# A change to a kernel

A Trainium2 kernel in raw Bass for eight cores. Each change is traced through the code before it is run; then its result is given, and at the end why.

## The inputs

From the reference program:

~~~python
kernel_name = 'mk_decoder_preln_d1_seqx_r8_33bf95'
~~~

The reference program's inputs, by name, type and shape, before any split over the cores:

~~~text
x: float32 [16, 56, 256]
ctx_2048: float32 [16, 1500, 256]
L0_attn_W_Q: float32 [16, 256, 128]
L0_attn_W_K: float32 [16, 256, 128]
L0_attn_W_V: float32 [16, 256, 128]
L0_attn_W_O: float32 [16, 128, 256]
L0_attn_b_Q: float32 [16, 128]
L0_attn_b_K: float32 [16, 128]
L0_attn_b_V: float32 [16, 128]
L0_attn_b_O: float32 [256]
L0_xattn_ln_w: float32 [256]
L0_xattn_ln_b: float32 [256]
L0_xattn_wq: float32 [2048, 256]
L0_xattn_wq_scale: float32 []
L0_xattn_q_in_scale: float32 [256]
L0_xattn_wqx: float32 [2048, 256]
L0_xattn_wqx_scale: float32 []
L0_xattn_qx_in_scale: float32 [256]
L0_xattn_wk: float32 [1024, 256]
L0_xattn_wk_scale: float32 []
L0_xattn_k_in_scale: float32 [256]
L0_xattn_wv: float32 [1024, 256]
L0_xattn_wv_scale: float32 []
L0_xattn_v_in_scale: float32 [256]
L0_xattn_w_kv_x: float32 [2048, 256]
L0_xattn_qln_w: float32 [128]
L0_xattn_qln_b: float32 [128]
L0_xattn_kln_w: float32 [128]
L0_xattn_kln_b: float32 [128]
L0_xattn_qxln_w: float32 [128]
L0_xattn_qxln_b: float32 [128]
L0_xattn_kxln_w: float32 [128]
L0_xattn_kxln_b: float32 [128]
L0_xattn_wproj: float32 [256, 4096]
L0_xattn_proj_w_scale: float32 []
L0_xattn_proj_in_scale: float32 []
L0_xattn_proj_smooth: float32 [4096]
L0_ffn_norm_w: float32 [256]
L0_ffn_gate_w: float32 [16, 256]
L0_ffn_gate_b: float32 [16]
L0_ffn_w1: float32 [16, 512, 256]
L0_ffn_b1: float32 [16, 512]
L0_ffn_w2: float32 [16, 256, 256]
L0_ffn_b2: float32 [16, 256]
~~~

## The kernel

This version passes the check below. Parts that the changes do not touch are left out, as marked.

~~~python
from collections import namedtuple
from contextlib import ExitStack
import numpy as np
import concourse.bass as bass
from concourse import mybir
F32 = mybir.dt.float32
F32R = mybir.dt.float32r
BF16 = mybir.dt.bfloat16
U16 = mybir.dt.uint16
ALU = mybir.AluOpType
ACT = mybir.ActivationFunctionType
AX_X = mybir.AxisListType.X
AX_XY = mybir.AxisListType.XY
NCORES = 8
B_ALL, S, C = 16, 56, 256
B = B_ALL // NCORES
SC = 1500
NH, G, D = 16, 8, 128
HPG = NH // G
KC = C // 128
# ... lines 21 to 24 left out
TT_C, NT_C = 125, 12
E, I, TOPK = 16, 256, 4
# ... lines 27 to 33 left out
V_QLW, V_QLB, V_KLW, V_KLB, V_QXLW, V_QXLB, V_KXLW, V_KXLB = 14, 15, 16, 17, 18, 19, 20, 21
# ... lines 35 to 42 left out
NA, NX = len(ATTN_CHUNKS), len(X_CHUNKS)
# ... lines 44 to 47 left out
KT_D = 2 * TT_C
ND = SC // KT_D
NLOAD = B * ND
UNITS_N = 4
NU = NLOAD * UNITS_N
NROW = G * NT_C
QN = HPG * S
QR = 128
NM = NH * S // QR
NCHUNK = B * NM
NW = 4
R1, R1_RAW, EARLY = 8, 10, 2
NSLOT, PC = 4, 3
def wait(eng, sem, n):
    if n > 0:
        eng.wait_ge(sem, n)
class Chain:
    def __init__(self, sem):
        self.eng, self.sem, self.n = None, sem, 0
    def on(self, eng):
        self.eng = eng
# ... lines 69 to 73 left out
def quantise(dve, link, out, y, work, m):
# ... lines 75 to 83 left out
    for done in k.w1_lo_done:
        wait(sp, done, e - R1_RAW + 1)
    sp.dma_start(k.w1_raw[e % R1_RAW], k.d_w1[e]).then_inc(k.w1_loaded[e % R1_RAW], 16)
def w1_upper(act, k, e):
    act.wait_ge(k.w1_loaded[e % R1_RAW], 16 * (e // R1_RAW + 1))
    act.activation(k.w1_hi[e % len(k.w1_hi)], k.w1_raw[e % R1_RAW], ACT.Copy).then_inc(k.w1_hi_done, 1)
def w1_lower(eng, k, e, kc):
    eng.wait_ge(k.w1_hi_done, e + 1)
    hi, lo = k.w1_hi[e % len(k.w1_hi)], k.w1_lo[e % len(k.w1_lo)]
    eng.tensor_tensor(lo[:, kc, :], k.w1_raw[e % R1_RAW][:, kc, :], hi[:, kc, :].bitcast(F32),
                      ALU.subtract).then_inc(k.w1_lo_done[kc], 1)
class KeyUnits:
# ... lines 96 to 98 left out
    def at(u):
        n, part = divmod(u, UNITS_N)
# ... lines 101 to 104 left out
    def split(self, n):
        at = slice(n % ND * KT_D, (n % ND + 1) * KT_D)
# ... lines 107 to 113 left out
    def split_hi(self, act, n):
        k = self.k
        act.wait_ge(k.cT_loaded[n % 3], 16 * (n // 3 + 1))
        act.activation(self.split(n)[0], self.stage(n), ACT.Copy).then_inc(k.cT_hi_done, 1)
    def square(self, act, u):
# ... lines 119 to 121 left out
        act.activation(k.sq[u % 4], k.p_keys[u % 2][0:TT_C], ACT.Square, scale=float(D) ** -0.5).then_inc(k.k_squared, 1)
    def split_lo(self, pool, n):
        k = self.k
        hi, lo = self.split(n)
        pool.wait_ge(k.cT_hi_done, n + 1)
        pool.tensor_tensor(lo, self.stage(n), hi.bitcast(F32), ALU.subtract).then_inc(k.cT_lo_done, 1)
# ... lines 128 to 142 left out
    def project(self, pe, u):
        k = self.k
        n, b, t0, half, tile = self.at(u)
        pe.wait_ge(k.cT_lo_done, n + 1)
        if u < UNITS_N:
            pe.wait_ge(k.wk_lo_done, half + 1)
        wait(pe, k.k_squared, u - 1)
        hi, lo = k.cT_hi[b], k.cT_lo[b]
        terms = [(x, w, kc) for kc in range(KC) for x, w in ((hi, k.wk_hi), (hi, k.wk_lo), (lo, k.wk_hi))]
        for i, (x, w, kc) in enumerate(terms):
            ins = pe.matmul(k.p_keys[u % 2][0:TT_C].rearrange("p g e -> p (g e)"), x[:, kc, t0:t0 + TT_C],
                            w[:, kc, half * CH:(half + 1) * CH], start=i == 0, stop=i == len(terms) - 1)
        ins.then_inc(k.k_projected, 1)
    def turn_rows(self, pe, b):
        k = self.k
        pe.wait_ge(k.wk_turn_read, HC)
        pe.wait_ge(k.k_powed, ND * (b + 1))
        pe.transpose(k.p_aux[0:NROW, 0:TT_C], k.krs[:, b, :], k.ident[0:TT_C, 0:TT_C]).then_inc(k.rows_turned, 1)
    def read_rows(self, act, b):
        k = self.k
        act.wait_ge(k.rows_turned, b + 1)
        act.activation(k.rows[:, b, :], k.p_aux[0:NROW, 0:TT_C], ACT.Copy).then_inc(k.rows_read, 1)
    def store_rows(self, sp, b):
        k = self.k
        sp.wait_ge(k.rows_read, b + 1)
        sp.dma_start(k.d_rows[b * G:(b + 1) * G, :].rearrange("g (t p) -> (g t) p", p=TT_C), k.rows[:, b, :]).then_inc(k.rows_stored[b], 16)
    def load_deviations(self, sp, i):
# ... lines 170 to 174 left out
        while row < QR:
            g, at = divmod(QR * m + row, QN)
            n = min(QN - at, QR - row)
            sp.dma_start(k.inv_dev(i)[row:row + n, :], k.d_rows[b * G + g:b * G + g + 1, :].to_broadcast([n, SC])).then_inc(k.dev_loaded[i % 2], 16)
# ... lines 179 to 184 left out
def row_deviation(dve, link, k, ve, var, scale=None):
# ... lines 186 to 208 left out
def in_order(steps):
    return [(name, n) for time, name, n in sorted(steps, key=lambda step: step[0])]
# ... lines 211 to 214 left out
A_UNIT_PARTS = ((16, 1.2, 12.0), (12, 12.0, 22.0))
A_POWER_LAG = 1.0
A_CONTEXT, A_SCALES = {"key_centre": (-2.0, 1.3), "key_hi": (-1.5, 1.4), "key_lo": (-1.4, 1.45)}, 6.4
# ... lines 218 to 222 left out
def spread(*parts):
    return [first + (last - first) * i / count for count, first, last in parts for i in range(count)]
def unit_steps(first, times, lags, power_lag):
    steps = []
    for u, at in enumerate(times, first):
# ... lines 228 to 231 left out
def attention_order():
    steps = [(-3, "turn_x", 0), (A_SCALES, "scales", 0)] + [(time, name, n) for name, times in A_CONTEXT.items() for n, time in enumerate(times)]
    times = spread(*A_UNIT_PARTS)
# ... lines 235 to 244 left out
def attention_phase(nc, k):
    order = attention_order()
    keys = KeyUnits(k)
    with ExitStack() as ctx:
# ... lines 249 to 277 left out
        scored, masked, maxed, signed = sig("scored"), sig("masked"), sig("maxed"), sig("signed")
        exped, inverted, weighed = sig("exped"), sig("inverted"), sig("weighed")
        mixed, mixed_read, summed, added = sig("mixed"), sig("mixed_read"), sig("summed"), k.attended
# ... lines 281 to 287 left out
        def sync(sp):
# ... lines 289 to 303 left out
            sp.dma_start(bo[:], k.d_bo.to_broadcast([T2, C])).then_inc(loaded, 16)
# ... lines 305 to 312 left out
        def scalar(act):
            act.wait_ge(sel_done, 1)
            act.activation(sel, sel_rows[:].unsqueeze(2).to_broadcast([T2, NA, T2]), ACT.Copy).then_inc(sel_ready, 1)
            for step, n in order:
                if step == "turn_x":
                    act.wait_ge(x_turned, 1)
                    act.activation(xT[:], k.tp[:, 0:KC, :], ACT.Copy).then_inc(x_copied, 1)
                if step == "key_hi":
                    act.wait_ge(wk_centred, n + 1)
                    act.activation(wk_half(k.wk_hi, n), wk_half(wk_raw, n), ACT.Copy).then_inc(wk_hi_done, 1)
                if step == "ctx_hi":
                    keys.split_hi(act, n)
                if step == "copy":
# ... lines 326 to 328 left out
                    act.activation(biased[i % 2], k.pj[n % 2], ACT.Copy).then_inc(biased_done, 1)
                if step == "values":
                    act.wait_ge(k.projected, n + 1)
                    wait(act, mixed, n // 3 - 1)
                    act.activation(k.v[n // 3 % 2][:].rearrange("p h e -> p (h e)"), k.pj[n % 2], ACT.Copy).then_inc(v_done, 1)
                if step == "turn_read":
                    j, r = divmod(n, 3)
                    act.wait_ge(turned, turn_use["turn", n] + 1)
                    wait(act, scored, j - 1)
                    act.activation((k.qT, k.kTs)[r][j % 2][:], k.tp, ACT.Copy).then_inc(turned_read, 1)
# ... lines 339 to 347 left out
                if step == "turn_w_read":
                    act.wait_ge(turned, turn_use["turn_w", n] + 1)
                    wait(act, mixed, n)
                    act.activation(k.aT[:], k.tp[0:T2], ACT.Copy).then_inc(turned_read, 1)
                if step == "mix_read":
                    act.wait_ge(mixed, n + 1)
                    wait(act, summed, n)
                    act.activation(zT[:], k.pz, ACT.Copy).then_inc(mixed_read, 1)
                if step == "k_square":
                    keys.square(act, n)
                if step == "keys_turn_read":
# ... lines 359 to 361 left out
                    act.activation(k.wkT[:, 2 * n:2 * n + 2], k.p_aux.rearrange("p (g k c) -> p g k c", g=2, k=KC), ACT.Copy,
                                   scale=k.vec[:, V_KXLW:V_KXLW + 1]).then_inc(wk_turn_read, 1)
# ... lines 364 to 395 left out
        def vector(dve):
# ... lines 397 to 402 left out
            dve.tensor_tensor(b_r[LO_ROW:], b_raw[LO_ROW:], b_r[LO_ROW:].bitcast(F32), ALU.subtract).then_inc(b_ready, 1)
            for step, n in order:
                if step == "key_centre":
# ... lines 406 to 409 left out
                    dve.tensor_tensor(heads, heads, w_mean[:].unsqueeze(3).to_broadcast([128, KC, HC, D]),
                                      ALU.subtract).then_inc(wk_centred, 1)
                if step == "key_lo":
                    dve.wait_ge(wk_hi_done, n + 1)
                    dve.tensor_tensor(wk_half(k.wk_lo, n), wk_half(wk_raw, n), wk_half(k.wk_hi, n).bitcast(F32),
                                      ALU.subtract).then_inc(k.wk_lo_done, 1)
# ... lines 416 to 438 left out
                if step == "mask":
                    s = n % 2
                    dve.wait_ge(scored, n + 1)
# ... lines 442 to 462 left out
        def tensor(pe):
            for step, n in order:
# ... lines 465 to 493 left out
                if step == "score":
                    pe.wait_ge(turned_read, turn_use["turn", 3 * n + 1] + 1)
# ... lines 496 to 498 left out
                    ins.then_inc(scored, 1)
# ... lines 500 to 505 left out
                if step == "mix":
# ... lines 507 to 511 left out
                    ins.then_inc(mixed, 1)
# ... lines 513 to 531 left out
X_HEAD_LAGS = {"score": 2.4, "greatest": 2.9, "exp": 3.1, "sum": 3.1, "weigh": 3.2, "turn_w": 3.8, "turn_w_read": 3.9, "mix": 4.4, "smooth": 5.0, "quantise": 5.9}
X_QUERY_LAGS = {"stats": 0.1, "power": 0.9, "apply": 1.6, "turn": 2.2, "turn_read": 2.3}
X_SPLIT_LAGS = {"query": 3.3, "query_hi": 3.8, "query_lo": 4.0}
# ... lines 535 to 537 left out
X_PART_LAGS = {"ctx_hi": -1.9, "ctx_lo": -1.8}
X_PARTS, X_PART_LOADS = 11, {4: (11,)}
X_TURN = -7.6
X_ROWS_AT = (-NX, 5 * NX)
X_ROWS = {"rows_turn": 1.4, "rows_read": 1.7}
def cross_order():
    steps = [(-NX, "norm_x", 0), (X_TURN, "turn_x", 0)]
    sources = []
    for c, (kind, j) in enumerate(X_CHUNKS):
        if kind not in sources:
            sources += [kind]
            steps += [(c + lag, name, len(sources) - 1) for name, lag in X_SOURCE_LAGS.items()]
        steps += [(c, "project", c)]
        steps += [(c + X_VALUES, "values", c)] if kind == "v" else [(c + lag, name, c) for name, lag in (X_QUERY_LAGS if kind == "x" else X_CHUNK_LAGS).items()]
# ... lines 552 to 558 stand in the diff
    steps += unit_steps(first, times, X_UNIT_LAGS, X_POWER_LAG)
    for n in range(first // UNITS_N, NLOAD):
        steps += [(times[UNITS_N * n - first] + lag, name, n) for name, lag in X_PART_LAGS.items()]
    steps += [(at + lag, name, b) for b, at in enumerate(X_ROWS_AT) for name, lag in X_ROWS.items()]
    return in_order(steps)
def cross_phase(nc, k):
    order = cross_order()
    keys = KeyUnits(k)
    with ExitStack() as ctx:
# ... lines 568 to 573 left out
        xn = sb("xn", [T2, C])
# ... lines 575 to 590 left out
        scored, biased, exped, smoothed = sig("scored"), sig("biased"), sig("exped"), sig("smoothed")
        inverted, weighed, mixed = sig("inverted"), sig("weighed"), sig("mixed")
# ... lines 593 to 615 left out
        def scalar(act):
            for step, n in order:
# ... lines 618 to 635 left out
                if step == "values":
                    half = X_CHUNKS[n][1]
                    act.wait_ge(projected, NA + n + 1)
                    act.activation(k.v[half][:].rearrange("p h e -> p (h e)"), k.pj[n % 2], ACT.Copy).then_inc(v_done, 1)
                if step == "apply":
                    i = norm_n[n]
                    act.wait_ge(shifted_mean, i + 1)
                    if i >= 2:
                        old = [c for c in norm_n if norm_n[c] == i - 2][0]
                        act.wait_ge(turned, turn_use["turn", old] + 1)
                    for h in range(HC):
                        ins = act.activation(k.tok[i % 2][:, h * D:(h + 1) * D], k.pj[n % 2][:, h * D:(h + 1) * D], ACT.Identity,
                                             scale=hrs[:, i % 2, h:h + 1], bias=hsh[:, i % 2, h:h + 1])
                    ins.then_inc(tok_done, 1)
                if step == "turn_read":
                    kind, j = X_CHUNKS[n]
                    ln = X_LN[kind]
                    act.wait_ge(turned, turn_use["turn", n] + 1)
                    src = k.tp
                    if kind == "q":
                        wait(act, scored, j - 1)
# ... lines 657 to 664 left out
                if step == "query_hi":
                    act.wait_ge(q_made, n + 1)
                    act.activation(k.q_hi[:, :, :, n * QN:(n + 1) * QN], q_at(n), ACT.Copy).then_inc(q_hi_done, 1)
# ... lines 668 to 679 left out
                if step == "turn_w_read":
                    act.wait_ge(turned, turn_use["turn_w", n] + 1)
                    wait(act, mixed, n)
                    act.activation(k.aT[:], k.tp[0:T2], ACT.Copy).then_inc(turned_read, 1)
                if step == "smooth":
                    act.wait_ge(mixed, n + 1)
# ... lines 686 to 711 left out
        def vector(dve):
            link = k.in_turn.on(dve)
            for step, n in order:
# ... lines 715 to 717 left out
                if step == "source_q":
                    dve.wait_ge(xy_done, n + 1)
                    quantise(dve, link, xq[:, X_SOURCE[sources[n]]], xy[:, n], xw[:], xm[:]).then_inc(xq_rounded, 1)
# ... lines 721 to 733 left out
                if step == "query_lo":
                    dve.wait_ge(q_hi_done, n + 1)
                    dve.tensor_tensor(k.q_lo[:, :, :, n * QN:(n + 1) * QN], q_at(n), k.q_hi[:, :, :, n * QN:(n + 1) * QN].bitcast(F32),
                                      ALU.subtract).then_inc(k.q_lo_done, 1)
# ... lines 738 to 740 left out
                if step == "greatest":
                    s = n % 2
                    dve.wait_ge(scored, n + 1)
# ... lines 744 to 750 left out
                if step == "quantise":
# ... lines 752 to 754 left out
                    quantise(dve, link, k.core[:, hs, :], y[n % 2][:], yw[:], ym[:]).then_inc(quantised, 1)
                if step == "k_sums":
                    keys.sums(dve, n)
        def tensor(pe):
            for step, n in order:
# ... lines 760 to 787 left out
                if step == "query":
                    before = order[:order.index((step, n))]
                    wait(pe, k.q_lo_done, n - 1)
                    wait(pe, k.rows_read, sum(s == "rows_turn" for s, _ in before))
# ... lines 792 to 796 left out
                    if n % 2 == 0:
                        pe.wait_ge(turned_read, turn_use["turn", chunk_of["x", n // 2]] + 1)
                        for b in range(B):
                            for m in range(NM):
                                if n // 2 * 2 * QN < QR * (m + 1) <= (n // 2 + 1) * 2 * QN:
                                    at = b * NM + m
# ... lines 803 to 810 left out
                if step == "rows_turn":
                    before = order[:order.index((step, n))]
                    wait(pe, k.q_lo_done, sum(s == "query" for s, _ in before))
                    keys.turn_rows(pe, n)
                if step == "score":
                    pe.wait_ge(turned_read, turn_use["turn", chunk_of["q", n]] + 1)
# ... lines 817 to 822 left out
                    ins.then_inc(scored, 1)
# ... lines 824 to 829 left out
                if step == "mix":
# ... lines 831 to 833 left out
                    for h in range(HC):
                        ins = pe.matmul(k.pz[:, h, :], k.v[n // 2][:, HC // HPG * (n % 2) + h // HPG, :], k.aT[:, h, :],
                                        start=True, stop=True)
                    ins.then_inc(mixed, 1)
                if step == "k_project":
                    keys.project(pe, n)
        return Phase(sync, scalar, gpsimd, vector, tensor)
GROUPS = ((0, 1), (2, 3), (4, 5, 6), (7, 8, 9), (10, 11), (12, 13))
SLOT_OF = (0, 1, 2, 3, 0, 1, 2, 3, 1, 2, 0, 1, 2, 3)
GROUP_OF = {i: n for n, group in enumerate(GROUPS) for i in group}
# ... lines 844 to 861 stand in the diff
            return ctx.enter_context(nc.sbuf_tensor(f"c_{name}", shape, dt))
        def sig(name):
            return k.sig(f"c_{name}")
        k.early_at = -(-nc.sbuf_base // 32) * 32
        c_hi, c_lo = sb("c_hi", [TT_C, NT_C, C], F32R), sb("c_lo", [TT_C, NT_C, C], F32R)
        P = [sb(f"P{j}", [QR, SC]) for j in range(2)]
        wv = sb("wv", [128, KC, G * D])
        UT = sb("UT", [128, KC, NM * QR])
        k.early_end = nc.sbuf_base
        mx, ebias = sb("mx", [QR, 2]), sb("ebias", [QR, 2])
        esum, rsum = sb("esum", [QR, 4]), sb("rsum", [QR, 4])
        y, ym, yw = (sb(name, [128, HC * QN], BF16) for name in ("y", "ym", "yw"))
        stage = k.stageT + [sb(f"stage{j}", [128, CH]) for j in range(ND - 3)]
        again = [buffer[:, 0:KC * KT_D].rearrange("p (k t) -> p k t", k=KC) for buffer in stage]
# ... lines 876 to 887 stand in the diff
        p_out = k.banks[:, 2, :]
        p_proj = k.banks[0:T2, 3, 0:C]
        wv_loaded, c_hi_done, c_lo_done = sig("wv_loaded"), sig("c_hi_done"), sig("c_lo_done")
        c_loaded = k.c_loaded
        scored, weighted, biased, exped, summed = k.scored, sig("weighted"), sig("biased"), sig("exped"), sig("summed")
        scaled, p_turned, PT_hi_done, PT_lo_done, mixed = sig("scaled"), sig("p_turned"), sig("PT_hi_done"), sig("PT_lo_done"), k.mixed
        UT_done, out_done, smoothed, quantised = sig("UT_done"), k.out_done, sig("smoothed"), sig("quantised")
        stage_loaded, again_hi_done = [sig(f"stage_loaded{j}") for j in range(ND)], sig("again_hi_done")
        again_lo_done = [sig("again_lo_done_pool"), sig("again_lo_done_dve")]
        p_hi_done, p_lo_done = sig("p_hi_done"), [sig("p_lo_done_pool"), sig("p_lo_done_dve")]
        p_used, projected, added = sig("p_used"), sig("projected"), sig("added")
        k.projected_out = added
        def scores(i):
            first = 0 if i in (1, 3) else 3
            return k.banks[:, first:first + 3, 0:SC // 3]
        def p_hi(c):
# ... lines 904 to 911 stand in the diff
        def slots(n):
            places = [SLOT_OF[i] for i in GROUPS[n]]
            return slice(min(places), max(places) + 1)
        def turned_at(i, r):
            return turn_banks[(3 * i + r) % 2]
        def mixed_at(n, kc):
            return mix_banks[kc][:, 0:len(GROUPS[n]) * QR]
        def out_at(n):
            return p_out[:, 0:len(GROUP_HEADS[n]) * QN]
        def heads_of(n):
            first = HPG * GROUP_HEADS[n][0]
            return slice(first, first + HPG * len(GROUP_HEADS[n])), GROUPS[n][0] // NM
        def again_lo(eng, j):
# ... lines 925 to 930 stand in the diff
                sp.dma_start(k.stageC[p % 2], k.d_ctx[p // NPC, :, PC * (p % NPC):PC * (p % NPC + 1), :]).then_inc(c_loaded[p % 2], 16)
            def load_again(j):
                sp.dma_start(again[j], k.d_ctxT[1, :, :, j * KT_D:(j + 1) * KT_D].rearrange("k p t -> p k t")).then_inc(stage_loaded[j], 16)
            def load_deviations(i):
                wait(sp, weighted, i - 1 if i >= 4 else 0)
                keys.load_deviations(sp, i)
            sp.wait_ge(k.q_lo_done, G)
# ... lines 938 to 944 left out
            for j in range(ND):
# ... lines 946 to 957 left out
            for i in range(12, NCHUNK):
                load_deviations(i)
            for c in range(NP):
                if c < NPW:
                    sp.wait_ge(again_lo_done[c % 2], c // 2 + 1)
                if c >= NPW:
                    done, n = p_lo_done[c % 2], (c - NPW) // 2 + 1
                    sp.wait_ge(done, n)
                sp.dma_start(p_w[c % NPW], k.d_proj_w[:, CW * c:CW * (c + 1), :]).then_inc(stage_loaded[c % NPW], 16)
            sp.wait_ge(c_lo_done, B * NPC)
            for e in range(EARLY):
                load_w1(sp, k, e)
# ... lines 970 to 993 stand in the diff
                act.activation(k.PT_hi[0:TT_C, SLOT_OF[i], 4 * r:4 * r + 4, :], turned_at(i, r), ACT.Copy).then_inc(PT_hi_done, 1)
            def mixture(n):
                act.wait_ge(mixed, MIX_STEPS * (n + 1))
                order = sorted(GROUPS[n], key=lambda i: SLOT_OF[i])
                for kc in range(KC):
                    at = 0
                    while at < len(order):
                        run = 1
                        while at + run < len(order) and order[at + run] == order[at] + run:
                            run += 1
                        first = order[at] % NM
                        ins = act.activation(UT[:, kc, first * QR:(first + run) * QR], mixed_at(n, kc)[:, at * QR:(at + run) * QR], ACT.Copy)
                        at += run
                ins.then_inc(UT_done, 1)
            def projection_hi(c):
                act.wait_ge(stage_loaded[c % NPW], 16 * (c // NPW + 2))
                if c == 0:
# ... lines 1011 to 1065 stand in the diff
            link = k.in_turn.on(dve)
            dve.wait_ge(k.q_lo_done, G)
# ... lines 1068 to 1075 stand in the diff
                wait(dve, p_turned, 3 * (i - 1))
                dve.tensor_tensor_reduce(P[i % 2][:].rearrange("p (a t) -> p a t", a=3), scores(i),
                                         k.inv_dev(i).rearrange("p (a t) -> p a t", a=3), 1.0, NEG, ALU.mult, ALU.max,
                                         mx[:, one]).then_inc(weighted, 1)
                dve.wait_ge(weighted, i + 1)
                link(dve.tensor_scalar(mx[:, one], mx[:, one], offset, None, ALU.add))
# ... lines 1082 to 1094 stand in the diff
                                  ALU.subtract).then_inc(PT_lo_done, 1)
            def quantised_output(n):
                hs, b = heads_of(n)
                count = hs.stop - hs.start
                size = count * S
                dve.wait_ge(out_done, n + 1)
                wait(dve, quantised, n)
                rsm = k.rsm[:, NH + hs.start:NH + hs.stop].unsqueeze(2).to_broadcast([128, count, S])
                dve.tensor_tensor(y[:, 0:size].rearrange("p (h s) -> p h s", h=count), out_at(n).rearrange("p (h s) -> p h s", h=count),
                                  rsm, ALU.mult).then_inc(smoothed, 1)
                dve.wait_ge(smoothed, n + 1)
# ... lines 1106 to 1155 stand in the diff
                    j = 4 * r + a
                    ins = pe.transpose(turned_at(i, r)[:, a, :], P[i % 2][:, j * TT_C:(j + 1) * TT_C], k.ident[:])
                ins.then_inc(p_turned, 1)
            def mix(n, step):
                pe.wait_ge(PT_lo_done, 3 * GROUPS[n][-1] + (MIX_STEP * (step + 1) - 1) // 4 + 1)
                if step == 0:
                    wait(pe, UT_done, n)
                    if n == 0:
                        pe.wait_ge(weighted, 4)
                if GROUPS[n][0] % NM == 0:
                    pe.wait_ge(c_lo_done, NPC * (GROUPS[n][0] // NM) + step + 1)
                for j in range(MIX_STEP * step, MIX_STEP * (step + 1)):
                    for kc in range(KC):
                        for t, (c, p) in enumerate(((c_hi, k.PT_hi), (c_hi, k.PT_lo), (c_lo, k.PT_hi))):
                            ins = pe.matmul(mixed_at(n, kc), c[:, j, kc * 128:(kc + 1) * 128], p[0:TT_C, slots(n), j, :],
                                            start=j == 0 and t == 0, stop=j == NT_C - 1 and t == 2)
                ins.then_inc(mixed, 1)
            def project_out(n):
                pe.wait_ge(UT_done, n + 1)
                wait(pe, smoothed, n)
                if n == 0:
                    pe.wait_ge(wv_loaded, 16)
                for i, g in enumerate(GROUP_HEADS[n]):
                    for kc in range(KC):
                        ins = pe.matmul(out_at(n)[:, i * QN:(i + 1) * QN], wv[:, kc, g * D:(g + 1) * D], UT[:, kc, g * QN:(g + 1) * QN],
                                        start=kc == 0, stop=kc == KC - 1)
                ins.then_inc(out_done, 1)
            def project(c):
                pe.wait_ge(p_lo_done[c % 2], c // 2 + 1)
                if c == 0:
                    pe.wait_ge(weighted, NCHUNK)
                if c >= NP // 2:
                    last = HPG * c - NH + HPG - 1
                    pe.wait_ge(quantised, [n + 1 for n in range(len(GROUPS)) if GROUPS[n][0] >= SECOND and last < heads_of(n)[0].stop][0])
                for t in range(CW):
                    n = CW * c + t
                    x = k.core[:, n, :] if n < NH else k.xout[:, n - NH, :]
                    pe.matmul(p_proj, x, p_hi(c)[:, t, :], start=n == 0, stop=False)
                    ins = pe.matmul(p_proj, x, p_lo(c)[:, t, :], start=False, stop=n == 2 * NH - 1)
                ins.then_inc(p_used if c < NP - 1 else projected, 1)
            pe.wait_ge(k.q_lo_done, G)
            pe.wait_ge(k.quantised, NQUAD)
# ... lines 1198 to 1225 stand in the diff
    BEST = 8
    AHEAD = NPH - 2
    with ExitStack() as ctx:
        def sb(name, shape, dt=F32):
            return ctx.enter_context(nc.sbuf_tensor(f"d_{name}", shape, dt))
        at = [k.early_at]
        def early(name, shape, dt=F32):
            size = int(np.prod(shape[1:])) * 4
            at[0] += size
            assert at[0] <= k.early_end
            return nc.alloc_sbuf_tensor_at(f"d_{name}", shape, dt, offset=at[0] - size)
# ... lines 1237 to 1241 left out
        w2 = [early(f"w2_{j}", [128, NI, C]) for j in range(R2)]
# ... lines 1243 to 1259 left out
        p_gate, py = k.banks[:, 6, :], k.banks[0:T2, 7, :]
# ... lines 1261 to 1263 left out
        w2_loaded += [(sem, 16 * (NQUAD // 2)) for sem in k.wo_loaded] + [(sem, 16 * (B * NT_C // PC // 2)) for sem in k.c_loaded] + [(sig("w2_loaded"), 0)]
# ... lines 1265 to 1273 left out
        mixed, finished = sig("mixed"), sig("finished")
        def sync(sp):
            def load_w2(e):
                wait(sp, mixed, e - R2 + 1)
                sp.dma_start(w2[e % R2][:], k.d_w2[e]).then_inc(w2_loaded[e % R2][0], 16)
            sp.wait_ge(k.mixed, MIX_STEPS * len(GROUPS))
            load_w1(sp, k, EARLY)
            load_w1(sp, k, EARLY + 1)
            sp.wait_ge(k.out_done, len(GROUPS))
# ... lines 1283 to 1298 left out
        def scalar(act):
# ... lines 1300 to 1303 left out
            act.activation(sel[:], sel_rows[:].unsqueeze(2).to_broadcast([128, E, T2]), ACT.Copy).then_inc(sel_ready, 1)
            act.wait_ge(b_loaded, 64)
            act.activation(b_r[:], b_raw[:], ACT.Copy).then_inc(b_copied, 1)
# ... lines 1307 to 1316 left out
            for s in range(E + 1):
                if s + 2 + AHEAD < E:
                    upper(s + 2 + AHEAD)
                if s < E:
                    act.wait_ge(clipped, s + 1)
                    wait(act, acted, s - 1)
                    act.activation(sg[s % 2][:], a[s % 2][:], ACT.Sigmoid, scale=1.702).then_inc(sigmoided, 1)
                if s >= 1:
                    e = s - 1
                    act.wait_ge(act_turned, e + 1)
                    wait(act, mixed, e - 1)
                    act.activation(aT[e % 2][:], turned_at[e % 2], ACT.Copy).then_inc(act_copied, 1)
        def gpsimd(pool):
            pool.wait_ge(k.out_done, len(GROUPS))
# ... lines 1331 to 1338 left out
            pool.tensor_tensor(b_r[LO_ROW:], b_raw[LO_ROW:], b_r[LO_ROW:].bitcast(F32), ALU.subtract).then_inc(b_ready, 1)
# ... lines 1340 to 1342 left out
        def vector(dve):
# ... lines 1344 to 1350 left out
            dve.tensor_tensor(x_lo[:], xT[:], x_hi[:].bitcast(F32), ALU.subtract).then_inc(x_ready, 1)
# ... lines 1352 to 1387 left out
            dve.wait_ge(mixed, E)
            dve.tensor_tensor(k.x[:], py[:, 0:C], k.x[:], ALU.add).then_inc(finished, 1)
        def tensor(pe):
# ... lines 1391 to 1394 left out
            def hidden_layer(e):
                for done in k.w1_lo_done:
                    pe.wait_ge(done, e + 1)
                wait(pe, hid_read, e - NPH + 1)
                terms = [(x, w, kc) for x, w in ((x_hi, k.w1_hi), (x_hi, k.w1_lo), (x_lo, k.w1_hi)) for kc in range(KC)]
# ... lines 1400 to 1407 left out
            def turn(e):
# ... lines 1409 to 1413 left out
            def output_layer(e):
# ... lines 1415 to 1418 left out
                ins.then_inc(mixed, 1)
# ... lines 1420 to 1443 left out
def decoder_layer(nc, d, out):
# ... lines 1445 to 1452 left out
    with ExitStack() as whole:
# ... lines 1454 to 1467 left out
        k.mixed, k.out_done = sig("context_mixed"), sig("context_out_done")
        k.dev_loaded = [sig(f"dev_loaded{j}") for j in range(2)]
        k.scored = sig("context_scored")
# ... lines 1471 to 1473 left out
        k.wo_loaded, k.c_loaded = ([sig(f"{name}_loaded{j}") for j in range(2)] for name in ("wo", "c"))
# ... lines 1475 to 1492 left out
        k.wk_hi, k.wk_lo = (placed(name, [128, KC, G * D], F32R) for name in ("wk_hi", "wk_lo"))
        in_wk = [over(f"inv_dev{j}", under, [128, SC]) for j, under in enumerate(("wk_hi", "wk_lo"))]
        k.q_hi, k.q_lo = (sb(whole, name, [128, KC, B, NH * S], F32R) for name in ("q_hi", "q_lo"))
        k.PT_hi, k.PT_lo = (placed(name, [128, NSLOT, NT_C, QR], F32R) for name in ("PT_hi", "PT_lo"))
# ... lines 1497 to 1503 left out
        k.stageC = [buffer[0:TT_C].rearrange("p j g e -> p (j g e)")[:, 0:PC * C].rearrange("p (t c) -> p t c", t=PC) for buffer in sq]
        k.w1_raw = [buffer[:].rearrange("p j g e -> p (j g e)").rearrange("p (k n) -> p k n", k=KC) for buffer in sq]
        def experts_in(buffer, axes):
            flat, size = buffer[:].rearrange(axes), KC * 2 * I
# ... lines 1508 to 1579 left out
def kernel(**inputs):
# ... lines 1581 to 1583 left out
    at = {n[len("L0_attn_"):]: a for n, a in f.items() if n.startswith("L0_attn_")}
# ... lines 1585 to 1628 left out
~~~

## The check

Each version is built for the chip and then run in the instruction-level simulator with its race detector on. The run must end, and the outputs must be finite and agree with the reference within bounds. A version can fail by a data race, a semaphore race, a deadlock, NaN or inf, wrong values, a read of memory that it has not written, or a refusal by the build. The simulator fills memory that was never written with NaN and refuses most reads of bytes that still belong to an earlier tile.

## Change 1, to the kernel above

~~~diff
--- before.py
+++ after.py
@@ -552,7 +552,7 @@
         steps += [(c + lag, name, j) for name, lag in X_HEAD_LAGS.items()] if kind == "q" else []
         if kind == "x":
             for i in range(2):
-                steps += [(c + i + lag, name, 2 * j + i) for name, lag in X_SPLIT_LAGS.items()]
+                steps += [(c + i / 2 + lag, name, 2 * j + i) for name, lag in X_SPLIT_LAGS.items()]
     steps += [(4 * NX, "offset_read", 0)]
     times = spread(*X_UNIT_PARTS)
     first = NU - len(times)
@@ -844,18 +844,35 @@
 GROUP_HEADS = ((0, 1), (2, 3), (4, 5, 6, 7), (0, 1, 2), (3, 4), (5, 6, 7))
 MIX_STEP = 3
 MIX_STEPS = NT_C // MIX_STEP
-MIX_ROUNDS = {3: (0, 0, 2), 4: (0, 2, 4), 5: (1, 0, 2), 6: (1, 2, 4), 7: (2, 0, 2), 8: (2, 2, 4), 10: (3, 0, 2), 11: (3, 2, 4), 12: (4, 0, 2), 13: (4, 2, 4), 14: (5, 0, 2), 15: (5, 2, 4)}
-OUT_ROUNDS = {5: 0, 7: 1, 9: 2, 12: 3, 14: 4, 16: 5}
-ROUNDS, START = 17, 3
+SECOND = NM
+CW = HPG
+NP = 2 * NH // CW
+NPC = NT_C // PC
+C_SCORE, C_TURN, C_HI, C_LO = (0.0, 0.1, 0.3), (1.05, 1.15, 1.2), (1.06, 1.16, 1.21), (1.07, 1.17, 1.22)
+C_CHUNK_LAGS, C_SCALE = {"soft": 0.5, "exp": 0.6, "sum": 0.65}, (0.7, 0.75, 0.8)
+C_LATE = (0.3, 0.2, 0.1)
+C_MIX, C_MIX_PACE = (2.4, 2.4, 1.4, 1.4, 1.4, 1.4), 0.5
+C_GROUP_LAGS = {"mixture": 1.9, "out": 2.1, "quantise": 2.3}
+C_CONTEXT, C_CONTEXT_LAGS = (-0.3, 0.3, 0.8, 1.3, 8.35, 8.85, 9.35, 9.85), {"ctx_hi": 0.0, "ctx_lo": 0.05}
+C_AGAIN, C_AGAIN_LAGS = (6.1, 6.2, 6.3, 6.4, 6.5, 6.6), {"again_hi": 0.0, "again_lo": 0.05}
+C_SPLIT, C_SPLIT_LAGS = ((4, 13.85, 14.0), (10, 14.3, 15.5), (2, 16.1, 16.2)), {"p_hi": 0.0, "p_lo": 0.05}
+C_PROJECT = ((5, 16.0, 16.4), (11, 16.6, 17.5))
+def context_order():
+    steps = []
+    for i in range(NCHUNK):
+        at = i + (C_LATE[i] if i < len(C_LATE) else 0.0)
+        steps += [(i + lag, "score", (i, t)) for t, lag in enumerate(C_SCORE)]
+        steps += [(at + lag, name, i) for name, lag in C_CHUNK_LAGS.items()]
+        steps += [(at + lag, name, (i, r)) for name, lags in (("scale", C_SCALE), ("turn", C_TURN), ("hi", C_HI), ("lo", C_LO)) for r, lag in enumerate(lags)]
+    for n, group in enumerate(GROUPS):
+        steps += [(group[-1] + C_MIX[n] + C_MIX_PACE * step, "mix", (n, step)) for step in range(MIX_STEPS)]
+        steps += [(group[-1] + C_MIX[n] + lag, name, n) for name, lag in C_GROUP_LAGS.items()]
+    for times, lags in ((C_CONTEXT, C_CONTEXT_LAGS), (C_AGAIN, C_AGAIN_LAGS), (spread(*C_SPLIT), C_SPLIT_LAGS), (spread(*C_PROJECT), {"project": 0.0})):
+        steps += [(time + lag, name, n) for name, lag in lags.items() for n, time in enumerate(times)]
+    return in_order(steps)
 def context_phase(nc, k):
-    NPC = NT_C // PC
-    SECOND = NM
-    CT_ROUND = SECOND - 1
-    C_ROUNDS = {0: (0, 1), 1: (2, 3), 8: (4, 5), 9: (6, 7)}
-    CW, NPW = HPG, ND
-    NP = 2 * NH // CW
-    SPLIT_ROUNDS = {13: (0, 1, 2, 3), 14: (4, 5, 6, 7, 8, 9, 10, 11, 12, 13), 15: (14, 15)}
-    PROJ_ROUNDS = {15: (0, 1, 2, 3, 4), 16: (5, 6, 7, 8, 9, 10, 11, 12, 13, 14, 15)}
+    order = context_order()
+    NPW = ND
     keys = KeyUnits(k)
     with ExitStack() as ctx:
         def sb(name, shape, dt=F32):
@@ -876,12 +893,12 @@
         p_w = [buffer[:].rearrange("p (h c) -> p h c", h=CW) for buffer in stage]
         def chunks_in(buffers):
             parts = []
-            for buffer in buffers:
-                flat = buffer[:].rearrange("p k n -> p (k n)")
+            for flat in buffers:
                 parts += [flat[:, n * CW * C:(n + 1) * CW * C].rearrange("p (h c) -> p h c", h=CW) for n in range(flat.shape[1] // (CW * C))]
             return parts
-        split_at = [chunks_in((k.cT_main[0], k.wk_hi)), chunks_in((k.cT_main[1], k.wk_lo))]
-        NPS = len(split_at[0])
+        split_at = [chunks_in((c[:].rearrange("p k n -> p (k n)"), w[:].rearrange("p k n -> p (k n)"), PT[:, 0:NSLOT // 2].rearrange("p s t q -> p (s t q)")))
+                    for c, w, PT in ((k.cT_main[0], k.wk_hi, k.PT_hi), (k.cT_main[1], k.wk_lo, k.PT_lo))]
+        NPS, IN_PT = len(split_at[0]), KC * SC // (CW * C) + KC * G * D // (CW * C)
         osc = sb("osc", [T2, 1])
         turn_banks = [k.banks[0:TT_C, j, :].rearrange("p (a q) -> p a q", a=4) for j in (6, 7)]
         mix_banks = [k.banks[:, j, :] for j in (0, 1)]
@@ -904,8 +921,6 @@
             return split_at[0][c % NPS]
         def p_lo(c):
             return split_at[1][c % NPS]
-        def there(i):
-            return 0 <= i < NCHUNK
         def slot_free(i):
             old = [n for n in range(i) if SLOT_OF[n] == SLOT_OF[i]]
             return MIX_STEPS * (GROUP_OF[old[-1]] + 1) if old else 0
@@ -925,6 +940,9 @@
             at = slice(j * KT_D, (j + 1) * KT_D)
             eng.wait_ge(again_hi_done, j + 1)
             eng.tensor_tensor(k.cT_main[1][:, :, at], again[j], k.cT_main[0][:, :, at].bitcast(F32), ALU.subtract).then_inc(again_lo_done[j % 2], 1)
+        def projection_lo(eng, c):
+            eng.wait_ge(p_hi_done, c + 1)
+            eng.tensor_tensor(p_lo(c), p_w[c % NPW], p_hi(c).bitcast(F32), ALU.subtract).then_inc(p_lo_done[c % 2], 1)
         def sync(sp):
             def load_C(p):
                 wait(sp, c_lo_done, p - 1)
@@ -970,24 +988,18 @@
         def scalar(act):
             def again_hi(j):
                 act.wait_ge(stage_loaded[j], 16)
-                act.wait_ge(scored, 3 * CT_ROUND + j // 2 + 1)
+                act.wait_ge(scored, 3 * (SECOND - 1) + j // 2 + 1)
                 act.activation(k.cT_main[0][:, :, j * KT_D:(j + 1) * KT_D], again[j], ACT.Copy).then_inc(again_hi_done, 1)
             def exp(i):
-                if not there(i):
-                    return
                 act.wait_ge(biased, i + 1)
                 act.activation(P[i % 2][:], P[i % 2][:], ACT.Exp, scale=SCALE, bias=ebias[:, i % 2:i % 2 + 1],
                                accum_out=esum[:, i % 4:i % 4 + 1]).then_inc(exped, 1)
             def scale(i, part):
-                if not there(i):
-                    return
                 if part == 0:
                     act.wait_ge(summed, i + 1)
                 at = P[i % 2][:, part * (SC // 3):(part + 1) * (SC // 3)]
                 act.mul(at, at, rsum[:, i % 4:i % 4 + 1]).then_inc(scaled, 1)
             def weights_hi(i, r):
-                if not there(i):
-                    return
                 act.wait_ge(p_turned, 3 * i + r + 1)
                 if r == 0:
                     wait(act, mixed, slot_free(i))
@@ -1011,55 +1023,48 @@
                     act.wait_ge(scored, 3 * NCHUNK)
                     act.wait_ge(weighted, NCHUNK)
                 wait(act, p_used, c - NPS + 1)
+                if c == IN_PT:
+                    act.wait_ge(mixed, MIX_STEPS * (len(GROUPS) - 1))
                 act.activation(p_hi(c), p_w[c % NPW], ACT.Copy).then_inc(p_hi_done, 1)
+            def split_C(p):
+                act.wait_ge(c_loaded[p % 2], 16 * (p // 2 + 1))
+                if p >= NPC:
+                    act.wait_ge(mixed, MIX_STEPS * GROUP_OF[SECOND - 1] + p % NPC + 1)
+                at = PC * (p % NPC)
+                act.activation(c_hi[:, at:at + PC, :], k.stageC[p % 2], ACT.Copy).then_inc(c_hi_done, 1)
             act.wait_ge(k.q_lo_done, G)
             act.wait_ge(k.quantised, NQUAD)
-            for s in range(ROUNDS):
-                if s <= START:
-                    exp(s)
-                    weights_hi(s - 2, 2)
-                    weights_hi(s - 1, 0)
-                    weights_hi(s - 1, 1)
-                    if s == START:
-                        weights_hi(s - 1, 2)
-                else:
-                    for r in range(3):
-                        if s == CT_ROUND:
-                            again_hi(2 * r)
-                            again_hi(2 * r + 1)
-                        weights_hi(s - 1, r)
-                    exp(s)
-                for part in range(3):
-                    scale(s, part)
-                if s in MIX_ROUNDS and MIX_ROUNDS[s][2] == MIX_STEPS and s < ROUNDS - 2:
-                    mixture(MIX_ROUNDS[s][0])
-                if s == ROUNDS - 2:
-                    mixture(MIX_ROUNDS[s][0])
-                for c in SPLIT_ROUNDS.get(s, ()):
-                    projection_hi(c)
+            for step, n in order:
+                if step == "exp":
+                    exp(n)
+                if step == "scale":
+                    scale(*n)
+                if step == "hi":
+                    weights_hi(*n)
+                if step == "mixture":
+                    mixture(n)
+                if step == "ctx_hi":
+                    split_C(n)
+                if step == "again_hi":
+                    again_hi(n)
+                if step == "p_hi":
+                    projection_hi(n)
             for e in range(EARLY):
                 w1_upper(act, k, e)
         def gpsimd(pool):
             def split_C(p):
                 at = slice(PC * (p % NPC), PC * (p % NPC + 1))
-                pool.wait_ge(c_loaded[p % 2], 16 * (p // 2 + 1))
-                if p >= NPC:
-                    pool.wait_ge(mixed, MIX_STEPS * GROUP_OF[SECOND - 1] + p % NPC + 1)
-                pool.tensor_copy(c_hi[:, at, :], k.stageC[p % 2]).then_inc(c_hi_done, 1)
                 pool.wait_ge(c_hi_done, p + 1)
                 pool.tensor_tensor(c_lo[:, at, :], k.stageC[p % 2], c_hi[:, at, :].bitcast(F32), ALU.subtract).then_inc(c_lo_done, 1)
             pool.wait_ge(k.q_lo_done, G)
             pool.wait_ge(k.quantised, NQUAD)
-            for s in range(ROUNDS):
-                if s == CT_ROUND:
-                    for j in range(0, ND, 2):
-                        again_lo(pool, j)
-                for p in C_ROUNDS.get(s, ()):
-                    split_C(p)
-                for c in SPLIT_ROUNDS.get(s, ()):
-                    if c % 2 == 0:
-                        pool.wait_ge(p_hi_done, c + 1)
-                        pool.tensor_tensor(p_lo(c), p_w[c % NPW], p_hi(c).bitcast(F32), ALU.subtract).then_inc(p_lo_done[0], 1)
+            for step, n in order:
+                if step == "ctx_lo":
+                    split_C(n)
+                if step == "again_lo" and n % 2 == 0:
+                    again_lo(pool, n)
+                if step == "p_lo" and n % 2 == 0:
+                    projection_lo(pool, n)
             for e in range(EARLY):
                 w1_lower(pool, k, e, 0)
         def vector(dve):
@@ -1068,8 +1073,6 @@
             dve.wait_ge(k.quantised, NQUAD)
             link(dve.tensor_tensor(osc[:], k.vec[0:T2, V_SPI:V_SPI + 1], k.vec[0:T2, V_SPW:V_SPW + 1], ALU.mult))
             def softmax_bias(i):
-                if not there(i):
-                    return
                 one, offset = slice(i % 2, i % 2 + 1), k.qb[:, i:i + 1]
                 dve.wait_ge(scored, 3 * (i + 1))
                 dve.wait_ge(k.dev_loaded[i % 2], 32 * (i // 2 + 1))
@@ -1082,13 +1085,9 @@
                 wait(dve, exped, i - 1)
                 dve.tensor_scalar(ebias[:, one], offset, mx[:, one], SCALE, ALU.subtract, ALU.mult).then_inc(biased, 1)
             def weight_sum(i):
-                if not there(i):
-                    return
                 dve.wait_ge(exped, i + 1)
                 dve.reciprocal(rsum[:, i % 4:i % 4 + 1], esum[:, i % 4:i % 4 + 1]).then_inc(summed, 1)
             def weights_lo(i, r):
-                if not there(i):
-                    return
                 at = (SLOT_OF[i], slice(4 * r, 4 * r + 4))
                 dve.wait_ge(PT_hi_done, 3 * i + r + 1)
                 dve.tensor_tensor(k.PT_lo[0:TT_C, at[0], at[1], :], turned_at(i, r), k.PT_hi[0:TT_C, at[0], at[1], :].bitcast(F32),
@@ -1106,50 +1105,37 @@
                 at, mw, ww = (t[:, 0:size].rearrange("p (h s) -> p h s", h=count) for t in (y, ym, yw))
                 quantise(dve, link, k.xout[:, hs, b * S:(b + 1) * S], at, ww, mw).then_inc(quantised, 1)
                 dve.wait_ge(quantised, n + 1)
-            for s in range(ROUNDS):
-                if s <= START:
-                    softmax_bias(s)
-                    weights_lo(s - 2, 2)
-                    weights_lo(s - 1, 0)
-                    weights_lo(s - 1, 1)
-                    if s == START:
-                        weights_lo(s - 1, 2)
-                else:
-                    for r in range(3):
-                        if s == CT_ROUND:
-                            again_lo(dve, 2 * r + 1)
-                        weights_lo(s - 1, r)
-                    softmax_bias(s)
-                weight_sum(s)
-                if s in OUT_ROUNDS:
-                    quantised_output(OUT_ROUNDS[s])
-                for c in SPLIT_ROUNDS.get(s, ()):
-                    if c % 2 == 1:
-                        dve.wait_ge(p_hi_done, c + 1)
-                        dve.tensor_tensor(p_lo(c), p_w[c % NPW], p_hi(c).bitcast(F32), ALU.subtract).then_inc(p_lo_done[1], 1)
+            for step, n in order:
+                if step == "soft":
+                    softmax_bias(n)
+                if step == "sum":
+                    weight_sum(n)
+                if step == "lo":
+                    weights_lo(*n)
+                if step == "quantise":
+                    quantised_output(n)
+                if step == "again_lo" and n % 2 == 1:
+                    again_lo(dve, n)
+                if step == "p_lo" and n % 2 == 1:
+                    projection_lo(dve, n)
             dve.wait_ge(projected, 1)
             dve.scalar_tensor_tensor(k.x[:], p_proj, osc[:], k.x[:], ALU.mult, ALU.add).then_inc(added, 1)
             dve.wait_ge(added, 1)
         def tensor(pe):
-            def score(i, *parts):
-                if not there(i):
-                    return
+            def score(i, t):
                 b, m = divmod(i, NM)
-                for t in parts:
-                    if t == 0:
-                        wait(pe, weighted, i - 1 if i in (1, 2, 3) else i)
-                    if i >= SECOND:
-                        for done in again_lo_done:
-                            pe.wait_ge(done, t + 1)
-                    at = slice(t * (SC // 3), (t + 1) * (SC // 3))
-                    hi, lo = (c[:, :, at] for c in k.cT_main)
-                    terms = [(x, c, kc) for kc in range(KC) for x, c in ((k.q_hi, hi), (k.q_hi, lo), (k.q_lo, hi))]
-                    for n, (x, c, kc) in enumerate(terms):
-                        ins = pe.matmul(scores(i)[:, t, :], x[:, kc, b, m * QR:(m + 1) * QR], c[:, kc, :], start=n == 0, stop=n == len(terms) - 1)
-                    ins.then_inc(scored, 1)
+                if t == 0:
+                    wait(pe, weighted, i - 1 if i in (1, 2, 3) else i)
+                if i >= SECOND:
+                    for done in again_lo_done:
+                        pe.wait_ge(done, t + 1)
+                at = slice(t * (SC // 3), (t + 1) * (SC // 3))
+                hi, lo = (c[:, :, at] for c in k.cT_main)
+                terms = [(x, c, kc) for kc in range(KC) for x, c in ((k.q_hi, hi), (k.q_hi, lo), (k.q_lo, hi))]
+                for n, (x, c, kc) in enumerate(terms):
+                    ins = pe.matmul(scores(i)[:, t, :], x[:, kc, b, m * QR:(m + 1) * QR], c[:, kc, :], start=n == 0, stop=n == len(terms) - 1)
+                ins.then_inc(scored, 1)
             def turn_weights(i, r):
-                if not there(i):
-                    return
                 pe.wait_ge(scaled, 3 * i + r + 1)
                 wait(pe, PT_lo_done, 3 * i + r - 1)
                 for a in range(4):
@@ -1198,28 +1184,17 @@
             pe.wait_ge(k.k_squared, NU)
             pe.wait_ge(k.rows_read, B)
             pe.wait_ge(k.qb_done, 1)
-            for s in range(ROUNDS):
-                n, first, last = MIX_ROUNDS.get(s, (0, 0, 0))
-                if s <= START:
-                    score(s, 0, 1, 2)
-                    turn_weights(s - 2, 2)
-                    turn_weights(s - 1, 0)
-                    turn_weights(s - 1, 1)
-                else:
-                    score(s, 0)
-                    turn_weights(s - 1, 0)
-                    score(s, 1)
-                    turn_weights(s - 1, 1)
-                    turn_weights(s - 1, 2)
-                    score(s, 2)
-                if s == START:
-                    turn_weights(s - 1, 2)
-                if s in OUT_ROUNDS:
-                    project_out(OUT_ROUNDS[s])
-                for step in range(first, last):
-                    mix(n, step)
-                for c in PROJ_ROUNDS.get(s, ()):
-                    project(c)
+            for step, n in order:
+                if step == "score":
+                    score(*n)
+                if step == "turn":
+                    turn_weights(*n)
+                if step == "mix":
+                    mix(*n)
+                if step == "out":
+                    project_out(n)
+                if step == "project":
+                    project(n)
         return Phase(sync, scalar, gpsimd, vector, tensor)
 def expert_phase(nc, k):
     R2, NPH = 12, 4
~~~

### Trace

1. Inventory.
- `cross_order`: the spacing of the query, `query_hi` and `query_lo` steps goes from i to i/2.
- Module constants: the round tables give way to times and `context_order`. `SECOND`, `CW`, `NP` and `NPC` become global.
- `chunks_in`/`split_at`: projection chunks gain `PT_hi`/`PT_lo` slots 0 and 1, with new `NPS` and `IN_PT`.
- `there` is removed, and `projection_lo` is a helper on Pool and DVE.
- ACT: `c_hi` is written by `activation` instead of Pool, and `projection_hi` gains a `mixed` wait.
- The ACT, Pool, DVE and PE loops follow `order`.

2. Sizes: B=2, NM=7, NCHUNK=14, ND=6, NPC=4, MIX_STEPS=4, NP=16. `CW*C`=512. `cT_main` has 3000//512=5 chunks, `wk_hi` 2048//512=4, and `PT[:, 0:2]` 2·12·128=3072, exactly 6. So NPS=15 and IN_PT=9. The slice p s t q is contiguous, so the rearrange is legal. No space is added.

3. Cross spacing. For an x chunk at c: queries at 3.3 and 3.8, hi at 3.8 and 4.3, lo at 4.0 and 4.5. `wait(pe, k.q_lo_done, n - 1)`: even with a next x chunk at c+1, query 2j+2 at 4.3 needs lo(2j) at 4.0, and query 2j+3 at 4.8 needs 4.5. The turned input is read at 2.3. Rows turns count the queries before them in the same list. Producers still precede consumers.

4. Can the new order deadlock? It cannot where each producer's time is below its consumer's. For chunk i≥3: score i+0, .1, .3; soft .5; exp .6; sum .65; scale .7 to .8; turn 1.05, 1.15, 1.2; hi and lo .01 and .02 later. `score(i,0)` waits weighted ≥ i, from soft(i-1) at i-.5. `turn(i,r)` waits PT_lo_done 3i+r-1, two turns back: turn(i,2) at 1.2 needs lo(i,0) at 1.07. `softmax_bias` waits p_turned 3(i-1), at i-.8 from i = 5 on (2.4 for i = 3, 3.3 for i = 4). Late chunks 0, 1, 2 have soft at .8, 1.7, 2.6, each before the first score part that needs it.

5. Mix times: group 0 at 3.4 to 4.9, group 1 at 5.4 to 6.9, group 2 at 7.4 to 8.9, group 3 at 10.4 to 11.9, group 4 at 12.4 to 13.9, group 5 at 14.4 to 15.9. One wait points forward: mix(0,0) at 3.4 has `pe.wait_ge(weighted, 4)`, from soft(3) at 3.5. Soft(3) needs scored 12 (PE at 3.3), p_turned 6 (2.4) and DVE past lo(2,2) at 3.32, whose turn is at 3.3. All are issued on PE before 3.4, so PE is released.

6. Slot reuse in ACT `weights_hi`: hi(4,0) at 5.06 needs mixed 4 (4.9). Hi(6) at 7.06 needs 8 (6.9), hi(8) at 9.06 needs 12 (8.9), hi(11) at 12.06 needs 16 (11.9). PT_lo_done for group 2's first step needs 19, lo(6,0) at 7.07, before 7.4. Mixtures fall at 5.3, 7.3, 9.3, 12.3, 14.3, 16.3, each before the next group's first mix. Outs are .2 later and quantise .4 later; `wait(pe, smoothed, n)` is met.

7. Does mixture(3) overwrite UT columns 0 to 383 that out(0) or out(1) still reads? It waits mixed 16, whose matmuls follow out(2) at 9.5 on PE, and the Trainium skill's TensorE page says matmuls complete in program order. Mixture(4) writes 384 to 639, while out(3) reads 0 to 335. These are disjoint.

8. Context split. ACT waits `c_loaded`, then for p=4 to 7 mixed 9 to 12 (7.4, 7.9, 8.4, 8.9), against its own times 8.35 to 9.85. Pool's `c_lo` waits `c_hi_done`, so it inherits that order. The stage is reloaded only after c_lo_done p-1, which follows both reads. ACT's start waits are the same two that Pool had. The Copy is fp32 SBUF to F32R SBUF, legal for ACT.

9. ACT now blocks on c_loaded for p=2 at .8, before exp(0) at .9, and DVE's sum(0) waits for exp(0), so weighted would stand at 1. Would SP place load_C(2) behind `load_deviations(4)`, which waits weighted 3? That would be a cycle. SP's lines 938 to 957 are left out. Deviations 0 to 3 carry no wait on `weighted`, and nothing printed puts the load behind a later one. No fault is shown.

10. Second context load: again_hi(0) at 6.1 waits scored 19 (6.0), (2) at 6.3 waits 20 (6.1), (4) at 6.5 waits 21 (6.3). Again_lo(5) at 6.65 ties with sum(6) on DVE. Each needs only ACT work near 6.6, so either order runs. Score(7,0) at 7.0 needs one lo on each engine, and both are done.

11. Projection splits: c=0 to 3 from 13.85, c=4 to 13 from 14.3 in steps of .12, c=14 and 15 at 16.1 and 16.15. c=0 waits scored 42 and weighted 14 (13.5), which frees cT_main and the deviations over wk. Load c≥6 waits p_lo(c-6), same parity: c=6 at 14.54 needs p_lo(0) at 13.9. c=15 waits p_used 1, project(0) at 16.0, and reuses chunk 0.

12. c=9 first writes PT slot 0. Slots 0 and 1 were last used by chunks 10 and 11, group 4. `act.wait_ge(mixed, MIX_STEPS * (len(GROUPS) - 1))` is 20, mix(4,3) at 13.9. Group 5 reads `slots(5)` = 2:4. DVE reads of PT_hi preceded PT_lo_done, which that mix awaited. P_lo into PT_lo follows p_hi_done, hence mixed 20 too.

13. Project times: 0 to 4 at 16.0 to 16.32, 5 to 15 from 16.6. c=8 needs quantised 4, and c=13 at 17.25 needs 6 (DVE 16.7), behind out(5) at 16.5. Mixture(5) at 16.3 sits behind p_hi(15), which needs only project(0). This drains.

14. The lifetime of PT now runs to project(14), where it used to end at mixed 24. The expert phase runs `sp.wait_ge(k.mixed, ...)` and then load_w1(2) and (3), and w1_upper(0) and (1) close ACT's list. Do those buffers lie in PT slots 0 and 1? The lines placing w1_hi, w1_lo and w1_raw (from 1508) are left out, so this stays open. W1_raw 0 and 1 are the sq buffers, freed by c_lo_done 8.

15. Banks: scores 0-2 or 3-5, turns 6 and 7, out 2, projection 3 after weighted 14. ACT reads a turn bank before DVE (`PT_hi_done`). No two engines meet in one bank. Names: `mixture` has its own local `order`, and the tuples unpack as `mix(*n)` and `scale(*n)`.

16. Weighing: every printed wait but that of mix(0,0) for weighted 4 has its producer issued first, and every reused buffer is guarded. The riskiest new access is p_hi(9) into PT_hi slot 0, closed by the wait for mixed 20. What remains is the far end of that lifetime against expert weight buffers, which would be a data race, and SP's load order. Neither is shown wrong, so a pass is the forecast.

Verdict before the run: it passes the check (chance of passing: 66 in 100).

### Result

The version passed the check.

## Why change 1 passed

A near version deadlocked:

~~~text
DeadlockException: Deadlock detected!
simulate(): machine quiescent with 14 timeline(s) still parked — deadlock:
  Core 0: PE waits for ACT, ACT waits for PE.
  Core 0: PE is stuck at I-4595 (EventSemaphore, just before kernel.py:1164): c_UT_done (Sem218) is 5 and must be >= 6. ACT I-1072 (Activation, kernel.py:1017) would add 1, but comes 4 instructions after I-1066, where ACT is stuck.
  Core 0: ACT is stuck at I-1066 (Activation, kernel.py:1026): c_p_used (Sem233) is 5 and must be >= 6. PE I-4606 (Matmult, kernel.py:1178) would add 1, but comes 1
~~~

From that version to this one:

~~~diff
--- before.py
+++ after.py
@@ -856,5 +856,5 @@
 C_CONTEXT, C_CONTEXT_LAGS = (-0.3, 0.3, 0.8, 1.3, 8.35, 8.85, 9.35, 9.85), {"ctx_hi": 0.0, "ctx_lo": 0.05}
 C_AGAIN, C_AGAIN_LAGS = (6.1, 6.2, 6.3, 6.4, 6.5, 6.6), {"again_hi": 0.0, "again_lo": 0.05}
-C_SPLIT, C_SPLIT_LAGS = ((4, 13.85, 14.0), (10, 14.3, 15.5), (2, 16.0, 16.2)), {"p_hi": 0.0, "p_lo": 0.05}
+C_SPLIT, C_SPLIT_LAGS = ((4, 13.85, 14.0), (10, 14.3, 15.5), (2, 16.1, 16.2)), {"p_hi": 0.0, "p_lo": 0.05}
 C_PROJECT = ((5, 16.0, 16.4), (11, 16.6, 17.5))
 def context_order():
@@ -894,10 +894,10 @@
         def chunks_in(buffers):
             parts = []
-            for buffer in buffers:
-                flat = buffer[:].rearrange("p k n -> p (k n)")
+            for flat in buffers:
                 parts += [flat[:, n * CW * C:(n + 1) * CW * C].rearrange("p (h c) -> p h c", h=CW) for n in range(flat.shape[1] // (CW * C))]
             return parts
-        split_at = [chunks_in((k.cT_main[0], k.wk_hi)), chunks_in((k.cT_main[1], k.wk_lo))]
-        NPS = len(split_at[0])
+        split_at = [chunks_in((c[:].rearrange("p k n -> p (k n)"), w[:].rearrange("p k n -> p (k n)"), PT[:, 0:NSLOT // 2].rearrange("p s t q -> p (s t q)")))
+                    for c, w, PT in ((k.cT_main[0], k.wk_hi, k.PT_hi), (k.cT_main[1], k.wk_lo, k.PT_lo))]
+        NPS, IN_PT = len(split_at[0]), KC * SC // (CW * C) + KC * G * D // (CW * C)
         osc = sb("osc", [T2, 1])
         turn_banks = [k.banks[0:TT_C, j, :].rearrange("p (a q) -> p a q", a=4) for j in (6, 7)]
@@ -1024,4 +1024,6 @@
                     act.wait_ge(weighted, NCHUNK)
                 wait(act, p_used, c - NPS + 1)
+                if c == IN_PT:
+                    act.wait_ge(mixed, MIX_STEPS * (len(GROUPS) - 1))
                 act.activation(p_hi(c), p_w[c % NPW], ACT.Copy).then_inc(p_hi_done, 1)
             def split_C(p):
~~~

The easiest break is ACT's `projection_hi` of chunks 14 and 15. At 16.1 and 16.15 they stand before `mixture(5)` at 16.3. PE runs `project_out(5)` at 16.5, which waits `c_UT_done` 6, and only then `project(5)` at 16.6. The deciding code is `wait(act, p_used, c - NPS + 1)`. With `NPS` = 5 + 4 + 6 = 15, chunk 14 waits for no `p_used` and chunk 15 for `p_used` 1, which `project(0)` at 16.0 gives. So ACT reaches the mixture.

The near version had `NPS` = 5 + 4 = 9. Chunk 14 needed 14 - 9 + 1 = 6, given by `project(5)`. The message shows this cycle: ACT has `c_p_used` 5 of 6, PE has `c_UT_done` 5 of 6. The rule, from code and message, is that each engine runs its list in order. The old kernel also had `NPS` 9, but in its round 15 `mixture` preceded the last splits.

The six added chunks lie in PT slots 0 and 1, last read by group 4. `act.wait_ge(mixed, MIX_STEPS * (len(GROUPS) - 1))` holds chunk 9 until `mixed` 20, and group 5 reads slots 2 and 3. Removing that wait is not run.

On a chip. No chip run of this version is shown, and a pass in the simulator leaves that open.

The trace in hindsight. Steps 2, 11 and 13 decided it: `NPS` 15, chunk 15 needing only `project(0)`, and mixture(5) behind it on ACT. The final step instead ranked the PT write of step 12 as riskiest; that guard is sound, but the near failure lay in the `p_used` wait.

One false step. Step 4, "For chunk i≥3 ... waits weighted ≥ i": for i = 3 the code gives `i - 1`, so 2; from i = 4 on it is i. The close survives, since soft(1) at 1.7 precedes 3.0.

Steps 9 and 14 rested on left-out lines. The pass settles, for the simulator, that the sync order does not deadlock and that no race with expert buffers over PT was found.

To carry over. When in-order engines get a new static order and a ring of reused buffers, compute for the last uses which consumer frees each slot (consumer c - ring size, which is a count of c - ring size + 1), and check that this consumer does not sit behind work the waiting engine issues later.
